# A change to a kernel

A Trainium2 kernel in raw Bass. Each change is traced through the code before it is run; then its result is given, and at the end why.

## The inputs

From the reference program:

~~~python
kernel_name = 'mk_adj_ffn_d2_adj_r2_fc4cd4'
~~~

The reference program's inputs, by name, type and shape:

~~~text
x: float32 [8, 1024, 128]
adj: float32 [8, 1024, 1024]
L0_gnn_W_w: float32 [128, 128]
L0_gnn_W_b: float32 [128]
L0_gnn_A: float32 [128, 128]
L0_gnn_gate_w: float32 [1, 256]
L0_gnn_gate_b: float32 [1]
L0_ffn_gamma: float32 [128]
L0_ffn_beta: float32 [128]
L0_ffn_Wr: float32 [128, 8]
L0_ffn_br: float32 [8]
L0_ffn_W1: float32 [8, 128, 256]
L0_ffn_b1: float32 [8, 256]
L0_ffn_W2: float32 [8, 256, 128]
L0_ffn_b2: float32 [8, 128]
L1_gnn_W: float32 [128, 128]
L1_gnn_b: float32 [128]
L1_gnn_alpha: float32 []
L1_ffn_Wr: float32 [128, 8]
L1_ffn_br: float32 [8]
L1_ffn_ln_g: float32 [8, 128]
L1_ffn_ln_b: float32 [8, 128]
L1_ffn_W1: float32 [8, 128, 512]
L1_ffn_b1: float32 [8, 512]
L1_ffn_W2: float32 [8, 512, 128]
L1_ffn_b2: float32 [8, 128]
~~~

## The kernel

This version passes the check below. Parts that the changes do not touch are left out, as marked.

~~~python
import concourse.bass as bass
from concourse import mybir
from contextlib import ExitStack
import numpy as np
P = 128
D = 128
NB = 8
T = 8
NODES = P * T
NTOK = NB * NODES
E = 8
TOPK = 2
HID = (256, 512)
CH = tuple(h // P for h in HID)
EPS = 1e-5
BIG = 3.0e38
TILE = 256
HALVES = TILE // P
NTILES = -(-((NTOK * TOPK + E * (TILE - 1)) // TILE) // 4) * 4
REGION = NTOK + TILE
SPARE = E * REGION
ZROWS = SPARE + (NTILES - NTOK * TOPK // TILE) * TILE
ROW = D + 2
NSPARE = (ZROWS - SPARE) // TILE
PADS = E + NSPARE
YROWS = NTOK * TOPK + PADS * TILE
WSCALE = 64.0
_WIDTHS = [
# ... lines 29 to 38 left out
NPARAM = _at
GROUPS = ((0, 3), (3, 6), (6, 8))
LN_STAT = ((T + 6, T + 8), (T + 6, T + 7))
LN_RATE = tuple(tuple(a + 4 for a in s) for s in LN_STAT)
LN_ALL = (LN_RATE[0], (LN_RATE[1][0], LN_RATE[1][1] + 2))
Y_ADDED = 2
CMB_GROUP, CMB_USED, CMB_ALL = (3, 1), (9, 3), (9 + 2 + T, 3)
R1_LOGITS, R1_GAP, R1_ALL = 1, (9, 10), (14, 15)
R2_BASE, R2_ALL = 6, 10
ZL_ALL = 4
NPREP = 9
def moe_gnn(nc, x, adj, params, w1_0, w2_0, w1_1, w2_1, out):
    f32, f16, i32, u32 = mybir.dt.float32, mybir.dt.float16, mybir.dt.int32, mybir.dt.uint32
    ALU, ACT, AX = mybir.AluOpType, mybir.ActivationFunctionType, mybir.AxisListType
    ds = bass.ds
    ctx = ExitStack()
    with ctx:
        def sb(name, shape, dt=f32):
            return ctx.enter_context(nc.sbuf_tensor(name, shape, dt))
        def sem(name):
            return ctx.enter_context(nc.semaphore(name))
        zq = [nc.dram_tensor(f"zq{l}", [ZROWS, ROW], f32).ap() for l in range(2)]
        yq = [nc.dram_tensor(f"yq{l}", [YROWS, D], f32).ap() for l in range(2)]
        xs = [nc.dram_tensor(f"xs{l}", [NTOK, D], f32).ap() for l in range(2)]
# ... lines 63 to 67 left out
        col = lambda name: par[:, COL[name][0]:COL[name][1]]
# ... lines 69 to 74 left out
        ident16 = sb("ident16", [P, P], f16)
# ... lines 76 to 79 left out
        xin = [sb(f"xin{i}", [P, T, D]) for i in range(2)]
# ... lines 81 to 86 left out
        dif = sb("dif", [P, T, D])
        x3 = [sb(f"x3_{i}", [P, T, D]) for i in range(2)]
# ... lines 89 to 105 left out
        M = sb("M", [P, T + 1, E], f16)
        pos, pp = sb("pos", [P, T, E]), sb("pp", [P, TOPK, T, E])
        alias = lambda buf, a, b: buf[:, :, :].rearrange("p a b -> p (a b)")[:, a:b]
        yflat = yin[:, :, :, :].rearrange("p a b c -> p (a b c)")
        zr = [yflat[:, i * HALVES * ROW:(i + 1) * HALVES * ROW].rearrange("p (s f) -> p s f", s=HALVES) for i in range(4)]
        ye = [alias(xin[0], i * HALVES * D, (i + 1) * HALVES * D).rearrange("p (s f) -> p s f", s=HALVES) for i in range(4)]
        wst = [alias(z, 0, 1024).rearrange("p (k n) -> p k n", k=2), zT[:, :].rearrange("p (k n) -> p k n", k=2)]
        padflat = alias(adjs[1], 0, PADS * HALVES * ROW)
        padrow = padflat.rearrange("p (k s f) -> p k s f", k=PADS, s=HALVES)
        ylast = [yin[:, :, :, :],
                 adjs[0][:, 0:2, :].rearrange("p a b -> p (a b)").rearrange("p (t k d) -> p t k d", t=T, k=TOPK)]
        h32 = [alias(n1[i], 0, 1024) for i in range(2)]
        h16 = [alias(dif, 0, 1024).bitcast(f16).rearrange("p (k n) -> p k n", k=2),
               alias(z, 0, 1024).bitcast(f16).rearrange("p (k n) -> p k n", k=2)]
        zTe = [hT[:, 256 * i:256 * i + 256].bitcast(f16) for i in range(2)]
        yT = [hT[:, 512 + 256 * i:768 + 256 * i] for i in range(2)]
        le = alias(n1[0], 0, NTILES * E).rearrange("p (i e) -> p i e", e=E)
# ... lines 123 to 125 left out
        ti = hT[:, 512:512 + 4 * NTILES].rearrange("p (k i) -> p k i", i=NTILES)
        bank = [ctx.enter_context(nc.psum_tensor(f"bank{i}", [P, 512], f32)) for i in range(8)]
        acc, trb, hb, pb = bank[0:2], bank[2:4], bank[4:6], bank[6:8]
        zt_ps = trb[0][:, 0:256].bitcast(f16)
        hid_ps = [[bank[0], bank[1]], [bank[4], bank[5]]]
        yT_ps, y_ps = pb[0], pb[1]
        s_par, s_prep, s_prepT, s_tab, s_tabc = (
            sem(n) for n in ("s_par", "s_prep", "s_prepT", "s_tab", "s_tabc"))
        class Layer:
            def __init__(self, l):
# ... lines 136 to 149 left out
                self.spare, self.pad_built = s("spare"), s("pad_built")
                self.w_in, self.w_hi, self.w_lo = [s("w_in0"), s("w_in1")], s("w_hi"), s("w_lo")
                self.b1_ps, self.b1_done = s("b1_ps"), s("b1_done")
                self.zr_in, self.y_st = [s(f"zr_in{i}") for i in range(4)], [s(f"y_st{i}") for i in range(4)]
                self.zt_ready, self.zt_done, self.hps, self.gelu = s("zt_ready"), s("zt_done"), s("hps"), s("gelu")
                self.hhi, self.h16 = s("hhi"), s("h16")
                self.yT_ps, self.yT_done, self.y_ps, self.y_done = s("yT_ps"), s("yT_done"), s("y_ps"), s("y_done")
        LY = [Layer(0), Layer(1)]
        f_in, f_sum, f_out = [sem("f_in0"), sem("f_in1")], sem("f_sum"), [sem("f_out0"), sem("f_out1")]
        f_add, s_tick = sem("f_add"), sem("s_tick")
        class Steps:
            def __init__(self, eng, s, per_call):
                self.eng, self.s, self.per = eng, s, per_call
            def begin(self, call):
                self.first, self.k = call * self.per, 0
            def put(self, ins):
                ins.then_inc(self.s, 1)
                self.k += 1
            def sync(self):
                self.eng.wait_ge(self.s, self.first + self.k)
            def link(self, ins):
                self.put(ins)
                self.sync()
            def end(self):
                assert self.k == self.per, (self.k, self.per)
        def batches(eng, step):
            step(0, 0, 0, 0)
            step(1, 0, 1, 1)
            with eng.Fori(1, NB // 2 - 1) as u:
                step(2 * u, u, 0, 2)
                step(2 * u + 1, u, 1, 3)
            step(NB - 2, NB // 2 - 1, 0, NB - 2)
            step(NB - 1, NB // 2 - 1, 1, NB - 1)
        def tiles(eng, step):
            for j in range(4):
                step(j, 0, j, j)
            with eng.Fori(1, NTILES // 4 - 1) as u:
                for j in range(4):
                    step(4 * u + j, u, j, 4 + j)
            for j in range(4):
                step(NTILES - 4 + j, NTILES // 4 - 1, j, NTILES - 4 + j)
        block = ctx.enter_context(nc.Block())
        @block.sync
        def _(sp):
            sp.dma_start(par[:, :], params).then_inc(s_par, 16)
            def load_x(l, b, u, j, least):
                y = LY[l]
                if least >= 2:
                    sp.wait_ge(y.cmb, CMB_ALL[l] * (b - 2) + CMB_USED[l])
                src = x_v if l == 0 else xs_v[0]
                sp.dma_start(xin[j][:, :, :], src[ds(b * P, P), :, :]).then_inc(y.x_in[j], 16)
                if l == 1:
                    if least >= 1:
                        sp.wait_ge(y.ln[0], LN_ALL[0][1] * (b - 1) + Y_ADDED)
                    sp.dma_start(yin[:, :, :, :], yq_v[0][ds(b * P, P), :, :, :]).then_inc(y.x_in[j], 16)
            def load_adj(l, b, u, j, least):
                y = LY[l]
                if least >= 2:
                    sp.wait_ge(y.acc_ready, 2 * b - 2)
                elif l == 1:
                    sp.wait_ge(LY[0].acc_ready, 2 * NB)
                for c in range(4):
                    sp.dma_start(adjs[j][:, 2 * c:2 * c + 2, :],
                                 adj[ds(b * T + 2 * c, 2), :, :].rearrange("t p i -> p t i")).then_inc(y.adj_in[j][c], 16)
            def store_x3(l, b, u, j, least):
                sp.wait_ge(LY[l].cmb, CMB_ALL[l] * (b + 1))
                sp.dma_start(xs_v[l][ds(b * P, P), :, :], x3[j][:, :, :]).then_inc(LY[l].x3_stored[j], 16)
            def graph(l):
                if l == 1:
                    for s in LY[0].y_st:
                        sp.wait_ge(s, 32 * (NTILES // 4))
                    for s in LY[0].x3_stored:
                        sp.wait_ge(s, 16 * (NB // 2))
                for b in range(2):
                    load_x(l, b, 0, b, b)
                    if l == 0:
                        load_adj(l, b, 0, b, b)
                def step(b, u, j, least):
                    if least < NB - 2:
                        load_adj(l, b + 2, u + 1, j, least + 2)
                        load_x(l, b + 2, u + 1, j, least + 2)
                    store_x3(l, b, u, j, least)
                batches(sp, step)
            def experts(l):
                y = LY[l]
                sp.wait_ge(s_tab, 3 * (l + 1))
                sp.wait_ge(y.pad_built, 2)
                for e in range(E):
                    first = sp.value_load(padtab[0:1, e:e + 1], min_val=e * REGION, max_val=e * REGION + NTOK)
                    sp.dma_start(zq[l][ds(first, TILE), :].rearrange("(s p) f -> p s f", p=P),
                                 padrow[:, e, :, :]).then_inc(y.pads, 16)
                for k in range(NSPARE):
                    sp.dma_start(zq[l][SPARE + k * TILE:SPARE + (k + 1) * TILE, :].rearrange("(s p) f -> p s f", p=P),
                                 padrow[:, E + k, :, :]).then_inc(y.spare, 16)
                sp.wait_ge(y.pads, 16 * E)
                for s in y.scat:
                    sp.wait_ge(s, 16 * TOPK * T * (NB // 2))
                def step(i, u, j, least):
                    row = sp.value_load(tab[0:1, 1, ds(i, 1)], min_val=0, max_val=ZROWS - TILE)
                    if least >= 4:
                        sp.wait_ge(y.y_st[j], 32 * u)
                    sp.dma_start(zr[j][:, :, :], zq[l][ds(row, TILE), :].rearrange("(s p) f -> p s f", p=P))\
                        .then_inc(y.zr_in[j], 16)
                    if l == 0 and least in (2, 3):
                        if least == 3:
                            sp.wait_ge(y.spare, 16 * NSPARE)
                        load_adj(1, least - 2, 0, least - 2, least - 2)
                for j in range(4):
                    step(j, 0, j, j)
                with sp.Fori(1, NTILES // 4 - 2) as u:
                    for j in range(4):
                        step(4 * u + j, u, j, 4 + j)
                sp.wait_ge(y.spare, 16 * NSPARE)
                for i in range(NTILES - NSPARE, NTILES):
                    step(i, i // 4, i % 4, i)
            graph(0)
            experts(0)
            graph(1)
            experts(1)
            for s in LY[1].y_st:
                sp.wait_ge(s, 32 * (NTILES // 4))
            for s in LY[1].x3_stored:
                sp.wait_ge(s, 16 * (NB // 2))
            def load_last(b, j):
                sp.dma_start(xin[j][:, :, :], xs_v[1][b * P:(b + 1) * P, :, :]).then_inc(f_in[j], 16)
                sp.dma_start(ylast[j], yq_v[1][b * P:(b + 1) * P, :, :, :]).then_inc(f_in[j], 16)
            load_last(0, 0)
            load_last(1, 1)
            for b in range(NB):
                j = b % 2
                sp.wait_ge(f_sum, b + 1)
                sp.dma_start(out_v[b * P:(b + 1) * P, :, :], xin[j][:, :, :]).then_inc(f_out[j], 16)
                if b + 2 < NB:
                    sp.wait_ge(f_out[j], 16 * (b // 2 + 1))
# ... lines 284 to 287 left out
        def _(act):
            def seeds(y, i, call, n, least):
                act.wait_ge(y.ln[i], LN_ALL[i][y.l] * call + LN_STAT[i][y.l])
                act.activation(ln_l[i][:, 0:n, :], ln_v[i][:, 0:n, :], ACT.Ln).then_inc(y.seed[i], 1)
                act.wait_ge(y.seed[i], 2 * call + 1)
                act.activation(ln_y[i][:, 0:n, :], ln_l[i][:, 0:n, :], ACT.Exp, scale=-0.5).then_inc(y.seed[i], 1)
            def normalise(y, i, call, dst, src):
                act.wait_ge(y.ln[i], LN_ALL[i][y.l] * call + LN_RATE[i][y.l])
                for t in range(T):
                    ins = act.activation(dst[:, t, :], src[:, t, :], ACT.Identity,
                                         bias=ln_m[i][:, t:t + 1], scale=ln_r[i][:, 0, t:t + 1])
                ins.then_inc(y.norm[i], 1)
            def ln1(l, n, j, least):
                y = LY[l]
                seeds(y, 0, n, 1, least)
                if least >= 2:
                    act.wait_ge(y.cmb, CMB_ALL[l] * (n - 2) + CMB_USED[l])
                normalise(y, 0, n, n1[j], xin[j])
            def t1_evac(l, n, least, hf):
                y = LY[l]
                if least >= 1 and hf == 0:
                    act.wait_ge(y.h_ready, 3 * n)
                act.wait_ge(y.t1_ready, 2 * n + hf + 1)
                act.activation(n1T[:, 512 * hf:512 * hf + 512], trb[hf][:, :], ACT.Copy).then_inc(y.t1_done, 1)
            def t2_evac(l, n, least, hf):
                y = LY[l]
                if least >= 1 and hf == 0:
                    act.wait_ge(y.lg_ready, n)
                act.wait_ge(y.t2_ready, 2 * n + hf + 1)
                act.activation(zT[:, 512 * hf:512 * hf + 512], trb[hf][:, :], ACT.Copy).then_inc(y.t2_done, 1)
            def acc_evac(l, b, least, hf):
                y = LY[l]
                act.wait_ge(y.acc_ready, 2 * b + hf + 1)
                if not (least == 0 and hf == 0):
                    act.wait_ge(y.hT_ready, 2 * b + hf)
                if l == 0:
                    act.activation(hpc[:, 0, :], acc[hf][:, :], ACT.Copy).then_inc(y.acc_done, 1)
                else:
                    act.activation(hpc[:, 0, :], acc[hf][:, :], ACT.Relu)
                    act.activation(hpc[:, 1, :], acc[hf][:, :], ACT.Relu, scale=-1.0).then_inc(y.acc_done, 1)
            def routing_exp(l, n):
                y = LY[l]
                act.wait_ge(y.r1, R1_ALL[l] * n + R1_GAP[l])
                act.activation(rt_e[:, :], rt_d[:, :], ACT.Exp).then_inc(y.rt_e, 1)
            def load_weights(l, e):
                j = e % 2
                act.dma_start(wst[j][:, 0, 0:HID[l]], w1_d[l][e]).then_inc(LY[l].w_in[j], 16)
                act.dma_start(wst[j][:, 1, 0:HID[l]], w2_d[l][e]).then_inc(LY[l].w_in[j], 16)
            def graph(l):
                y = LY[l]
                ln1(l, 0, 0, 0)
                ln1(l, 1, 1, 1)
                for hf in range(2):
                    t1_evac(l, 0, 0, hf)
                load_weights(l, 0)
                load_weights(l, 1)
                for e in range(E):
                    j = e % 2
                    act.wait_ge(y.w_in[j], 32 * (e // 2 + 1))
                    act.activation(w1q[l][:, e, 0, :], wst[j][:, 0, 0:HID[l]], ACT.Copy,
                                   scale=g64[:, l, e:e + 1]).then_inc(y.w_hi, 1)
                    act.activation(w2q[l][:, e, 0, :], wst[j][:, 1, 0:HID[l]], ACT.Copy,
                                   scale=WSCALE).then_inc(y.w_hi, 1)
                    if e + 2 < E:
                        act.wait_ge(y.w_hi, 2 * (e + 1))
                        act.wait_ge(y.w_lo, 2 * (e + 1))
                        act.wait_ge(y.b1_ps, e + 1)
                        load_weights(l, e + 2)
                def step(b, u, j, least):
                    acc_evac(l, b, least, 0)
                    if least < NB - 1:
                        for hf in range(2):
                            t1_evac(l, b + 1, least + 1, hf)
                    acc_evac(l, b, least, 1)
                    if least >= 1:
                        for hf in range(2):
                            t2_evac(l, b - 1, least - 1, hf)
                        routing_exp(l, b - 1)
                    if l == 0:
                        act.wait_ge(y.cmb, CMB_ALL[0] * b + CMB_USED[0])
                        act.activation(ge[:, :], gl[:, :], ACT.Exp, scale=-1.0).then_inc(y.gate_e, 1)
                    seeds(y, 1, b, 1 + l, least)
                    normalise(y, 1, b, z, x3[j])
                    act.wait_ge(y.norm[1], b + 1)
                    if least >= 2:
                        act.wait_ge(y.scat[j], 16 * TOPK * T * u)
                    act.activation(zrow16[j][:, :, 0, 0:D], z[:, :, :], ACT.Copy).then_inc(y.zhi, 1)
                    if least < NB - 2:
                        ln1(l, b + 2, j, least + 2)
                batches(act, step)
                for hf in range(2):
                    t2_evac(l, NB - 1, NB - 1, hf)
                routing_exp(l, NB - 1)
            def experts(l):
                y = LY[l]
                act.wait_ge(s_tab, 3 * (l + 1))
                def expert(i):
                    return act.value_load(tab[0:1, 0, ds(i, 1)], min_val=0, max_val=E - 1)
                def gelu(i, least):
                    e = expert(i)
                    k = least % 2
                    if least >= 2:
                        act.wait_ge(y.h16, i - 1)
                    for c in range(CH[l]):
                        if c % 2 == 0:
                            act.wait_ge(y.hps, CH[l] // 2 * i + c // 2 + 1)
                        ins = act.activation(h32[k][:, 256 * c:256 * c + 256],
                                             hid_ps[k][c // 2][:, 256 * (c % 2):256 * (c % 2) + 256], ACT.Gelu,
                                             bias=b1tab[l][:, ds(e * CH[l] + c, 1)], scale=1.0 / WSCALE)
                        if c % 2 == 1:
                            ins.then_inc(y.gelu, 1)
                def yt(i, least):
                    e = expert(i)
                    k = least % 2
                    act.wait_ge(y.yT_ps, i + 1)
                    if least >= 2:
                        act.wait_ge(y.y_ps, i - 1)
                    act.activation(yT[k], yT_ps[:, 0:TILE], ACT.Identity,
                                   bias=col(f"b2_{l}")[:, ds(e, 1)], scale=1.0 / WSCALE).then_inc(y.yT_done, 1)
                def step(i, u, j, least):
                    gelu(i, least)
                    if least >= 1:
                        yt(i - 1, least - 1)
                tiles(act, step)
                yt(NTILES - 1, NTILES - 1)
            act.wait_ge(s_par, 16)
            act.wait_ge(s_prep, NPREP)
            for l in range(2):
# ... lines 416 to 418 left out
        def _(pe):
            ident = col("ident_gate")[:, 0:P]
            def t1(l, n, least):
                y, j = LY[l], least % 2
                pe.wait_ge(y.norm[0], n + 1)
                for hf in range(2):
                    if least >= 1:
                        pe.wait_ge(y.t1_done, 2 * n - 1 + hf)
                    if least >= 3:
                        pe.wait_ge(y.t2_done, 2 * (n - 3) + hf + 1)
                    for t in range(4):
                        ins = pe.transpose(trb[hf][:, t * P:t * P + P], n1[j][:, 4 * hf + t, :], ident)
                    ins.then_inc(y.t1_ready, 1)
            def h_rows(l, n, least):
                y = LY[l]
                w = col(f"wt{l}")
                for g, (a, b) in enumerate(GROUPS):
                    pe.wait_ge(y.t1_done, 2 * n + (1 if g == 0 else 2))
                    if least >= 1 or g == 2:
                        pe.wait_ge(y.h_done, 3 * n + (g == 2))
# ... lines 439 to 508 left out
            def graph(l):
                y = LY[l]
                t1(l, 0, 0)
                h_rows(l, 0, 0)
                for e in range(E):
                    pe.wait_ge(y.w_in[e % 2], 32 * (e // 2 + 1))
                    beta = col("beta") if l == 0 else col("lnb")[:, e:e + 1]
                    for c in range(CH[l]):
                        k = e * CH[l] + c
                        ins = pe.matmul(pb[1][:, k:k + 1], wst[e % 2][:, 0, c * P:c * P + P], beta, start=True, stop=True)
                    ins.then_inc(y.b1_ps, 1)
                def step(b, u, j, least):
                    aggregate(l, b, u, least, 0)
                    if least < NB - 1:
                        t1(l, b + 1, least + 1)
                    aggregate(l, b, u, least, 1)
                    if least >= 1:
                        t2(l, b - 1, least - 1, least == NB - 1)
                    if least < NB - 1:
                        h_rows(l, b + 1, least + 1)
                    if least >= 1:
                        logits(l, b - 1, least - 1, least == NB - 1)
                    if least == 0:
                        pe.wait_ge(y.b1_done, 1)
                        pe.wait_ge(s_prep, NPREP + 1)
                    hp_rows(l, b, least)
                    if least >= 1:
                        ranks(l, b - 1, least - 1, least == NB - 1)
                batches(pe, step)
                t2(l, NB - 1, NB - 1, True)
                logits(l, NB - 1, NB - 1, True)
                ranks(l, NB - 1, NB - 1, True)
            def experts(l):
                y = LY[l]
                nb = CH[l] // 2
                pe.wait_ge(s_tab, 3 * (l + 1))
                def expert(i):
                    return pe.value_load(tab[0:1, 0, ds(i, 1)], min_val=0, max_val=E - 1)
                def turn(i, u, least):
                    j = least % 4
                    pe.wait_ge(y.zr_in[j], 16 * u + 16)
                    if least >= 1:
                        pe.wait_ge(y.zt_done, i)
                    rows = zr[j][:, :, :].bitcast(f16)
                    for k in range(2):
                        for s in range(HALVES):
                            ins = pe.transpose(zt_ps[:, (2 * k + s) * P:(2 * k + s + 1) * P],
                                               rows[:, s, k * D:k * D + D], ident16[:, :])
                    ins.then_inc(y.zt_ready, 1)
                def up(i, least):
                    k = least % 2
                    e = expert(i)
                    pe.wait_ge(y.zt_done, i + 1)
                    if least >= 2:
                        pe.wait_ge(y.gelu, nb * (i - 1))
                    for c in range(CH[l]):
                        o = hid_ps[k][c // 2][:, 256 * (c % 2):256 * (c % 2) + 256]
                        for n, (w, v) in enumerate(((0, 0), (0, 1), (1, 0))):
                            ins = pe.matmul(o, w1q[l][:, ds(e, 1), w, c * P:c * P + P],
                                            zTe[k][:, 256 * v:256 * v + 256], start=(n == 0), stop=(n == 2))
                        if c % 2 == 1:
                            ins.then_inc(y.hps, 1)
                def down(i, least):
                    k = least % 2
                    e = expert(i)
                    pe.wait_ge(y.h16, i + 1)
                    if least >= 1:
                        pe.wait_ge(y.yT_done, i)
                    for c in range(CH[l]):
                        for n, (w, v) in enumerate(((0, 0), (0, 1), (1, 0))):
                            ins = pe.matmul(yT_ps[:, 0:TILE], w2q[l][:, ds(e, 1), w, c * P:c * P + P],
                                            h16[k][:, v, 256 * c:256 * c + 256],
                                            start=(c == 0 and n == 0), stop=(c == CH[l] - 1 and n == 2))
                    ins.then_inc(y.yT_ps, 1)
                def turn_back(i, least):
                    k = least % 2
                    pe.wait_ge(y.yT_done, i + 1)
                    if least >= 1:
                        pe.wait_ge(y.y_done, i)
                    for s in range(HALVES):
                        ins = pe.transpose(y_ps[:, s * P:s * P + P], yT[k][:, s * P:s * P + P], ident)
                    ins.then_inc(y.y_ps, 1)
                turn(0, 0, 0)
                def step(i, u, j, least):
                    if least >= 2:
                        turn_back(i - 2, least - 2)
                    if least < NTILES - 1:
                        turn(i + 1, u + (j == 3), least + 1)
                    up(i, least)
                    if least >= 1:
                        down(i - 1, least - 1)
                tiles(pe, step)
                turn_back(NTILES - 2, NTILES - 2)
                down(NTILES - 1, NTILES - 1)
                turn_back(NTILES - 1, NTILES - 1)
            pe.wait_ge(s_par, 16)
            pe.wait_ge(s_prep, NPREP)
            pe.matmul(pb[0][:, 0:E], beta_b[:, :], col("wr0"), start=True, stop=True).then_inc(s_prepT, 1)
            for l in range(2):
                graph(l)
                experts(l)
        @block.vector
        def _(dve):
            V = nc.vector
# ... lines 613 to 649 left out
            def prepare():
                ops = [
                    V.tensor_copy(tri16[:, :], col("before")),
                    V.tensor_copy(ones16[:, :], col("ones")),
                    V.tensor_copy(ident16[:, :], col("ident_gate")[:, 0:P]),
                    V.tensor_scalar(gwr[:, :], col("wr0"), col("gamma"), None, ALU.mult),
                    V.tensor_scalar(beta_b[:, :], col("ones"), col("beta"), None, ALU.mult),
                    V.tensor_scalar(g64[:, 0, :], col("ones")[:, 0:E], col("gamma"), WSCALE, ALU.mult, ALU.mult),
                    V.tensor_scalar(g64[:, 1, :], col("lng"), WSCALE, None, ALU.mult),
                    V.tensor_scalar(nalpha[:, :], col("alpha"), -1.0, None, ALU.mult),
                    V.memset(M[:, :, :], 0.0),
                ]
                for ins in ops:
                    ins.then_inc(s_prep, 1)
                dve.wait_ge(s_prep, len(ops))
                assert len(ops) == NPREP
                dve.wait_ge(s_prepT, 1)
                tt_(br0f[:, :], pb[0][:, 0:E], col("br0"), ALU.add).then_inc(s_prep, 1)
                dve.wait_ge(s_prep, NPREP + 1)
            def graph(l):
# ... lines 670 to 673 left out
                W = D + 1 if l == 0 else D
                bias = col(f"bias{l}")
                def ln1_stats(n, u, j):
                    ln1.begin(n)
                    dve.wait_ge(y.x_in[j], (16 + 16 * l) * (u + 1))
                    if l == 1:
                        for k in range(TOPK):
                            ln1.link(tt_(xin[j][:, :, :], xin[j][:, :, :], yin[:, :, k, :], ALU.add))
                    statistics(y, 0, xin[j], ln1)
                def h_evac(n, least):
                    j = least % 2
                    if least >= 2:
                        dve.wait_ge(y.acc_ready, 2 * n - 2)
                    for g, (a, b) in enumerate(GROUPS):
                        dve.wait_ge(y.h_ready, 3 * n + g + 1)
                        src = hb[g % 2][:, 0:(b - a) * (D + 1)].rearrange("p (t w) -> p t w", w=D + 1)[:, :, 0:W]
                        tt_(h[j][:, a:b, 0:W], src, bt(bias, b - a), ALU.add).then_inc(y.h_done, 1)
                def hT_evac(b, hf):
                    dve.wait_ge(y.acc_done, 2 * b + hf + 1)
                    o = hT[:, 512 * hf:512 * hf + 512]
                    if l == 0:
                        ins = V.scalar_tensor_tensor(out=o, in0=hpc[:, 0, :], scalar=0.2, in1=hpc[:, 0, :],
                                                     op0=ALU.mult, op1=ALU.max)
                    else:
                        ins = V.scalar_tensor_tensor(out=o, in0=hpc[:, 1, :], scalar=nalpha[:, 0:1],
                                                     in1=hpc[:, 0, :], op0=ALU.mult, op1=ALU.add)
                    ins.then_inc(y.hT_ready, 1)
# ... lines 701 to 709 left out
                    def choose(src, m, oh):
                        r1.link(tt_(cand[:, :, :], src[:, :, :], bc(m[:, :], E), ALU.is_equal))
                        r1.link(tt_(cand[:, :, :], cand[:, :, :], bt(col("rev"), T), ALU.mult))
                        r1.link(V.tensor_reduce(c1[:, :], cand[:, :, :], AX.X, ALU.max))
                        r1.link(tt_(oh[:, :, :], bt(col("rev"), T), bc(c1[:, :], E), ALU.is_equal))
# ... lines 715 to 756 left out
                def gate(b, j):
                    dve.wait_ge(y.gate_e, b + 1)
                    cmb.link(V.tensor_scalar(gc[:, :], ge[:, :], 1.0, None, ALU.add))
                    cmb.link(V.reciprocal(gc[:, :], gc[:, :]))
                    for t in range(T):
                        cmb.put(V.scalar_tensor_tensor(out=x3[j][:, t, :], in0=dif[:, t, :], scalar=gc[:, t:t + 1],
                                                       in1=x3[j][:, t, :], op0=ALU.mult, op1=ALU.add))
                def rows(b, u, j):
                    zl.begin(b)
                    dve.wait_ge(y.zhi, b + 1)
                    zl.link(tt_(zrow16[j][:, :, 0, D:2 * D], z[:, :, :], zrow16[j][:, :, 0, 0:D], ALU.subtract))
                    zl.put(V.tensor_copy(zrow16[j][:, :, 1, 0:2 * D], zrow16[j][:, :, 0, 0:2 * D]))
                    zl.link(V.tensor_copy(zrowu[j][:, :, :, D], tid[:, :].rearrange("p (t k) -> p t k", k=TOPK)))
                    zl.put(V.tensor_scalar(tid[:, :], tid[:, :], float(NODES * TOPK), None, ALU.add))
                    zl.end()
# ... lines 772 to 789 left out
                def step(b, u, j, least):
                    hT_evac(b, 0)
                    hT_evac(b, 1)
                    if least < NB - 1:
                        h_evac(b + 1, least + 1)
                    if least >= 1:
                        route_1(b - 1)
                    combine(b, u, j, least)
                    if least >= 1:
                        route_2(b - 1, u, 1 - j)
                    if l == 0:
                        gate(b, j)
                    cmb.sync()
                    cmb.end()
                    ln2.begin(b)
                    statistics(y, 1, x3[j], ln2)
                    inverse_root(y, 1, b, least, ln2)
                    if least < NB - 2:
                        ln1_stats(b + 2, u + 1, j)
                    rows(b, u, j)
                    if least < NB - 2:
                        inverse_root(y, 0, b + 2, least + 2, ln1)
# ... lines 812 to 837 left out
            def experts(l):
                y = LY[l]
                nb = CH[l] // 2
                dve.wait_ge(s_tab, 3 * (l + 1))
                def z_evac(i, least):
                    k = least % 2
                    dve.wait_ge(y.zt_ready, i + 1)
                    if least >= 2:
                        dve.wait_ge(y.hps, nb * (i - 1))
                    V.tensor_copy(zTe[k], zt_ps).then_inc(y.zt_done, 1)
                def split(i, least):
                    k, n = least % 2, HID[l] * TILE // P
                    dve.wait_ge(y.gelu, nb * (i + 1))
                    if least >= 2:
                        dve.wait_ge(y.yT_ps, i - 1)
                    V.tensor_copy(h16[k][:, 0, 0:n], h32[k][:, 0:n]).then_inc(y.hhi, 1)
                    dve.wait_ge(y.hhi, i + 1)
                    tt_(h16[k][:, 1, 0:n], h32[k][:, 0:n], h16[k][:, 0, 0:n], ALU.subtract).then_inc(y.h16, 1)
                def y_evac(i, least):
                    j = least % 4
                    dve.wait_ge(y.y_ps, i + 1)
                    for s in range(HALVES):
                        ins = V.tensor_scalar(ye[j][:, s, :], y_ps[:, s * P:s * P + P], zr[j][:, s, D + 1:D + 2],
                                              None, ALU.mult)
                    ins.then_inc(y.y_done, 1)
                z_evac(0, 0)
                def step(i, u, j, least):
                    if least < NTILES - 1:
                        z_evac(i + 1, least + 1)
                    if least >= 1:
                        split(i - 1, least - 1)
                    if least >= 2:
                        y_evac(i - 2, least - 2)
                tiles(dve, step)
                y_evac(NTILES - 2, NTILES - 2)
                split(NTILES - 1, NTILES - 1)
                y_evac(NTILES - 1, NTILES - 1)
            dve.wait_ge(s_par, 16)
            prepare()
            for l in range(2):
# ... lines 878 to 880 left out
            for b in range(NB):
                j = b % 2
                dve.wait_ge(f_in[j], 32 * (b // 2 + 1))
                tt_(xin[j][:, :, :], xin[j][:, :, :], ylast[j][:, :, 0, :], ALU.add).then_inc(f_add, 1)
                dve.wait_ge(f_add, b + 1)
                tt_(xin[j][:, :, :], xin[j][:, :, :], ylast[j][:, :, 1, :], ALU.add).then_inc(f_sum, 1)
        @block.gpsimd
        def _(pool):
            def pass_on(call):
                pool.wait_ge(s_tick, call + 1)
                pool.tensor_tensor(tick[:, 2:3], tick[:, 0:1], tick[:, 1:2], ALU.add).then_inc(s_tick, 1)
            pool.wait_ge(s_par, 16)
            pool.memset(tick[:, :], 0.0).then_inc(s_tick, 1)
            pool.wait_ge(s_tick, 1)
            for l in range(2):
                y = LY[l]
                def send(b, u, j, least):
                    if least == NB - 1:
                        pool.wait_ge(y.acc_ready, 2 * NB)
                        pool.memset(padflat, 0.0).then_inc(y.pad_built, 1)
                        pool.wait_ge(y.pad_built, 1)
                        pool.tensor_copy(padrow[:, :, :, D].bitcast(u32),
                                         col("pad_dest").rearrange("p (k s) -> p k s", s=HALVES)).then_inc(y.pad_built, 1)
                    pool.wait_ge(y.zl, ZL_ALL * (b + 1))
                    pool.wait_ge(y.r2, R2_ALL * (b + 1))
                    pass_on(l * (NB + NTILES) + b)
                    for t in range(T):
                        for k in range(TOPK):
                            pool.indirect_dma_start(
                                out=zq[l], out_offset=bass.IndirectOffsetOnAxis(ap=idx[j][:, t, k:k + 1], axis=0),
                                in_=zrow[j][:, t, k, :], in_offset=None).then_inc(y.scat[j], 16)
                batches(pool, send)
                def give_back(i, u, j, least):
                    pool.wait_ge(y.y_done, i + 1)
                    pass_on(l * (NB + NTILES) + NB + i)
                    for s in range(HALVES):
                        pool.indirect_dma_start(
                            out=yq[l],
                            out_offset=bass.IndirectOffsetOnAxis(ap=zr[j][:, s, D:D + 1].bitcast(u32), axis=0),
                            in_=ye[j][:, s, :], in_offset=None).then_inc(y.y_st[j], 16)
                tiles(pool, give_back)
def _columns(**given):
    import numpy as _np
    a = _np.zeros((P, NPARAM), _np.float32)
    for name, v in given.items():
        lo, hi = COL[name]
        a[:, lo:hi] = v
    return a
def kernel(**inputs):
# ... lines 930 to 950 left out
        before=(p[:, None] < p[None, :]), ones=1.0, rev=E - _np.arange(E), region=_np.arange(E) * REGION,
# ... lines 952 to 957 left out
    down = lambda w, l: w.reshape(E, CH[l], P, D).transpose(0, 2, 1, 3).reshape(E, P, HID[l])
# ... lines 959 to 965 left out
    args = [nc.dram_tensor(k, v.shape, _mybir.dt.from_np(v.dtype), kind="ExternalInput").ap() for k, v in arrays.items()]
    out = nc.dram_tensor("out_dram", (NTOK, D), _mybir.dt.float32, kind="ExternalOutput").ap()
# ... lines 968 to 971 left out
~~~

## The check

Each version is built for the chip and then run in the instruction-level simulator with its race detector on. The run must end, and the outputs must be finite and agree with the reference within bounds. A version can fail by a data race, a semaphore race, a deadlock, NaN or inf, wrong values, a read of memory that it has not written, or a refusal by the build. The simulator fills memory that was never written with NaN and refuses most reads of bytes that still belong to an earlier tile.

## Change 1, to the kernel above

~~~diff
--- before.py
+++ after.py
@@ -16,7 +16,7 @@
 BIG = 3.0e38
 TILE = 256
 HALVES = TILE // P
-NTILES = -(-((NTOK * TOPK + E * (TILE - 1)) // TILE) // 4) * 4
+NTILES = -(-((NTOK * TOPK + E * (TILE - 1)) // TILE) // 8) * 8
 REGION = NTOK + TILE
 SPARE = E * REGION
 ZROWS = SPARE + (NTILES - NTOK * TOPK // TILE) * TILE
@@ -107,7 +107,8 @@
         pos, pp = sb("pos", [P, T, E]), sb("pp", [P, TOPK, T, E])
         alias = lambda buf, a, b: buf[:, :, :].rearrange("p a b -> p (a b)")[:, a:b]
         yflat = yin[:, :, :, :].rearrange("p a b c -> p (a b c)")
-        zr = [yflat[:, i * HALVES * ROW:(i + 1) * HALVES * ROW].rearrange("p (s f) -> p s f", s=HALVES) for i in range(4)]
+        zplace = [yflat[:, i * HALVES * ROW:(i + 1) * HALVES * ROW] for i in range(7)] + [alias(xin[1], 0, HALVES * ROW)]
+        zr = [a.rearrange("p (s f) -> p s f", s=HALVES) for a in zplace]
         ye = [alias(xin[0], i * HALVES * D, (i + 1) * HALVES * D).rearrange("p (s f) -> p s f", s=HALVES) for i in range(4)]
         wst = [alias(z, 0, 1024).rearrange("p (k n) -> p k n", k=2), zT[:, :].rearrange("p (k n) -> p k n", k=2)]
         padflat = alias(adjs[1], 0, PADS * HALVES * ROW)
@@ -115,8 +116,7 @@
         ylast = [yin[:, :, :, :],
                  adjs[0][:, 0:2, :].rearrange("p a b -> p (a b)").rearrange("p (t k d) -> p t k d", t=T, k=TOPK)]
         h32 = [alias(n1[i], 0, 1024) for i in range(2)]
-        h16 = [alias(dif, 0, 1024).bitcast(f16).rearrange("p (k n) -> p k n", k=2),
-               alias(z, 0, 1024).bitcast(f16).rearrange("p (k n) -> p k n", k=2)]
+        h16 = [alias(a, 0, 1024).bitcast(f16).rearrange("p (k n) -> p k n", k=2) for a in (dif, z, x3[0], x3[1])]
         zTe = [hT[:, 256 * i:256 * i + 256].bitcast(f16) for i in range(2)]
         yT = [hT[:, 512 + 256 * i:768 + 256 * i] for i in range(2)]
         le = alias(n1[0], 0, NTILES * E).rearrange("p (i e) -> p i e", e=E)
@@ -126,7 +126,7 @@
         ti = hT[:, 512:512 + 4 * NTILES].rearrange("p (k i) -> p k i", i=NTILES)
         bank = [ctx.enter_context(nc.psum_tensor(f"bank{i}", [P, 512], f32)) for i in range(8)]
         acc, trb, hb, pb = bank[0:2], bank[2:4], bank[4:6], bank[6:8]
-        zt_ps = trb[0][:, 0:256].bitcast(f16)
+        zt_ps = [a[:, 0:256].bitcast(f16) for a in trb]
         hid_ps = [[bank[0], bank[1]], [bank[4], bank[5]]]
         yT_ps, y_ps = pb[0], pb[1]
         s_par, s_prep, s_prepT, s_tab, s_tabc = (
@@ -150,11 +150,12 @@
                 self.spare, self.pad_built = s("spare"), s("pad_built")
                 self.w_in, self.w_hi, self.w_lo = [s("w_in0"), s("w_in1")], s("w_hi"), s("w_lo")
                 self.b1_ps, self.b1_done = s("b1_ps"), s("b1_done")
-                self.zr_in, self.y_st = [s(f"zr_in{i}") for i in range(4)], [s(f"y_st{i}") for i in range(4)]
                 self.zt_ready, self.zt_done, self.hps, self.gelu = s("zt_ready"), s("zt_done"), s("hps"), s("gelu")
                 self.hhi, self.h16 = s("hhi"), s("h16")
                 self.yT_ps, self.yT_done, self.y_ps, self.y_done = s("yT_ps"), s("yT_done"), s("y_ps"), s("y_done")
         LY = [Layer(0), Layer(1)]
+        zr_in, y_st = [sem(f"zr_in{i}") for i in range(8)], [sem(f"y_st{i}") for i in range(8)]
+        ROUNDS = NTILES // 8
         f_in, f_sum, f_out = [sem("f_in0"), sem("f_in1")], sem("f_sum"), [sem("f_out0"), sem("f_out1")]
         f_add, s_tick = sem("f_add"), sem("s_tick")
         class Steps:
@@ -180,14 +181,20 @@
                 step(2 * u + 1, u, 1, 3)
             step(NB - 2, NB // 2 - 1, 0, NB - 2)
             step(NB - 1, NB // 2 - 1, 1, NB - 1)
-        def tiles(eng, step):
-            for j in range(4):
-                step(j, 0, j, j)
-            with eng.Fori(1, NTILES // 4 - 1) as u:
-                for j in range(4):
-                    step(4 * u + j, u, j, 4 + j)
-            for j in range(4):
-                step(NTILES - 4 + j, NTILES // 4 - 1, j, NTILES - 4 + j)
+        def tiles(eng, step, expert=None):
+            def run(first, u, least):
+                e = []
+                if expert is not None:
+                    e = [expert(first - 1), expert(first - 2)] if least else [None, None]
+                for j in range(8):
+                    if expert is not None:
+                        e = [expert(first + j)] + e[0:2]
+                    step(first + j, u, j, least + j, e)
+                return e
+            run(0, 0, 0)
+            with eng.Fori(1, NTILES // 8 - 1) as u:
+                run(8 * u, u, 8)
+            return run(NTILES - 8, NTILES // 8 - 1, NTILES - 8)
         block = ctx.enter_context(nc.Block())
         @block.sync
         def _(sp):
@@ -216,8 +223,8 @@
                 sp.dma_start(xs_v[l][ds(b * P, P), :, :], x3[j][:, :, :]).then_inc(LY[l].x3_stored[j], 16)
             def graph(l):
                 if l == 1:
-                    for s in LY[0].y_st:
-                        sp.wait_ge(s, 32 * (NTILES // 4))
+                    for s in y_st:
+                        sp.wait_ge(s, 32 * ROUNDS)
                     for s in LY[0].x3_stored:
                         sp.wait_ge(s, 16 * (NB // 2))
                 for b in range(2):
@@ -244,30 +251,28 @@
                 sp.wait_ge(y.pads, 16 * E)
                 for s in y.scat:
                     sp.wait_ge(s, 16 * TOPK * T * (NB // 2))
-                def step(i, u, j, least):
+                for s in y.x3_stored:
+                    sp.wait_ge(s, 16 * (NB // 2))
+                def step(i, u, j, least, e):
                     row = sp.value_load(tab[0:1, 1, ds(i, 1)], min_val=0, max_val=ZROWS - TILE)
-                    if least >= 4:
-                        sp.wait_ge(y.y_st[j], 32 * u)
+                    if least >= 8:
+                        sp.wait_ge(y_st[j], 32 * (ROUNDS * l + u))
+                    if least == NTILES - NSPARE:
+                        sp.wait_ge(y.spare, 16 * NSPARE)
                     sp.dma_start(zr[j][:, :, :], zq[l][ds(row, TILE), :].rearrange("(s p) f -> p s f", p=P))\
-                        .then_inc(y.zr_in[j], 16)
-                    if l == 0 and least in (2, 3):
-                        if least == 3:
+                        .then_inc(zr_in[j], 16)
+                    if l == 0 and least in (6, 7):
+                        if least == 6:
                             sp.wait_ge(y.spare, 16 * NSPARE)
-                        load_adj(1, least - 2, 0, least - 2, least - 2)
-                for j in range(4):
-                    step(j, 0, j, j)
-                with sp.Fori(1, NTILES // 4 - 2) as u:
-                    for j in range(4):
-                        step(4 * u + j, u, j, 4 + j)
-                sp.wait_ge(y.spare, 16 * NSPARE)
-                for i in range(NTILES - NSPARE, NTILES):
-                    step(i, i // 4, i % 4, i)
+                        load_adj(1, least - 6, 0, least - 6, least - 6)
+                assert NSPARE <= 8
+                tiles(sp, step)
             graph(0)
             experts(0)
             graph(1)
             experts(1)
-            for s in LY[1].y_st:
-                sp.wait_ge(s, 32 * (NTILES // 4))
+            for s in y_st:
+                sp.wait_ge(s, 32 * 2 * ROUNDS)
             for s in LY[1].x3_stored:
                 sp.wait_ge(s, 16 * (NB // 2))
             def load_last(b, j):
@@ -383,8 +388,7 @@
                 act.wait_ge(s_tab, 3 * (l + 1))
                 def expert(i):
                     return act.value_load(tab[0:1, 0, ds(i, 1)], min_val=0, max_val=E - 1)
-                def gelu(i, least):
-                    e = expert(i)
+                def gelu(i, e, least):
                     k = least % 2
                     if least >= 2:
                         act.wait_ge(y.h16, i - 1)
@@ -396,20 +400,17 @@
                                              bias=b1tab[l][:, ds(e * CH[l] + c, 1)], scale=1.0 / WSCALE)
                         if c % 2 == 1:
                             ins.then_inc(y.gelu, 1)
-                def yt(i, least):
-                    e = expert(i)
-                    k = least % 2
+                def yt(i, e, least):
                     act.wait_ge(y.yT_ps, i + 1)
+                    act.activation(yT[least % 2], yT_ps[:, 0:TILE], ACT.Identity,
+                                   bias=col(f"b2_{l}")[:, ds(e, 1)], scale=1.0 / WSCALE).then_inc(y.yT_done, 1)
+                def step(i, u, j, least, e):
+                    gelu(i, e[0], least)
                     if least >= 2:
-                        act.wait_ge(y.y_ps, i - 1)
-                    act.activation(yT[k], yT_ps[:, 0:TILE], ACT.Identity,
-                                   bias=col(f"b2_{l}")[:, ds(e, 1)], scale=1.0 / WSCALE).then_inc(y.yT_done, 1)
-                def step(i, u, j, least):
-                    gelu(i, least)
-                    if least >= 1:
-                        yt(i - 1, least - 1)
-                tiles(act, step)
-                yt(NTILES - 1, NTILES - 1)
+                        yt(i - 2, e[2], least - 2)
+                e = tiles(act, step, expert)
+                yt(NTILES - 2, e[1], NTILES - 2)
+                yt(NTILES - 1, e[0], NTILES - 1)
             act.wait_ge(s_par, 16)
             act.wait_ge(s_prep, NPREP)
             for l in range(2):
@@ -545,19 +546,16 @@
                 def expert(i):
                     return pe.value_load(tab[0:1, 0, ds(i, 1)], min_val=0, max_val=E - 1)
                 def turn(i, u, least):
-                    j = least % 4
-                    pe.wait_ge(y.zr_in[j], 16 * u + 16)
-                    if least >= 1:
-                        pe.wait_ge(y.zt_done, i)
+                    j, k = least % 8, least % 2
+                    pe.wait_ge(zr_in[j], 16 * (ROUNDS * l + u + 1))
                     rows = zr[j][:, :, :].bitcast(f16)
-                    for k in range(2):
+                    for v in range(2):
                         for s in range(HALVES):
-                            ins = pe.transpose(zt_ps[:, (2 * k + s) * P:(2 * k + s + 1) * P],
-                                               rows[:, s, k * D:k * D + D], ident16[:, :])
+                            ins = pe.transpose(zt_ps[k][:, (2 * v + s) * P:(2 * v + s + 1) * P],
+                                               rows[:, s, v * D:v * D + D], ident16[:, :])
                     ins.then_inc(y.zt_ready, 1)
-                def up(i, least):
+                def up(i, e, least):
                     k = least % 2
-                    e = expert(i)
                     pe.wait_ge(y.zt_done, i + 1)
                     if least >= 2:
                         pe.wait_ge(y.gelu, nb * (i - 1))
@@ -568,12 +566,9 @@
                                             zTe[k][:, 256 * v:256 * v + 256], start=(n == 0), stop=(n == 2))
                         if c % 2 == 1:
                             ins.then_inc(y.hps, 1)
-                def down(i, least):
-                    k = least % 2
-                    e = expert(i)
+                def down(i, e, least):
+                    k = least % 4
                     pe.wait_ge(y.h16, i + 1)
-                    if least >= 1:
-                        pe.wait_ge(y.yT_done, i)
                     for c in range(CH[l]):
                         for n, (w, v) in enumerate(((0, 0), (0, 1), (1, 0))):
                             ins = pe.matmul(yT_ps[:, 0:TILE], w2q[l][:, ds(e, 1), w, c * P:c * P + P],
@@ -589,17 +584,19 @@
                         ins = pe.transpose(y_ps[:, s * P:s * P + P], yT[k][:, s * P:s * P + P], ident)
                     ins.then_inc(y.y_ps, 1)
                 turn(0, 0, 0)
-                def step(i, u, j, least):
+                def step(i, u, j, least, e):
+                    if least < NTILES - 1:
+                        turn(i + 1, u + (j == 7), least + 1)
+                    up(i, e[0], least)
+                    if least >= 3:
+                        turn_back(i - 3, least - 3)
                     if least >= 2:
-                        turn_back(i - 2, least - 2)
-                    if least < NTILES - 1:
-                        turn(i + 1, u + (j == 3), least + 1)
-                    up(i, least)
-                    if least >= 1:
-                        down(i - 1, least - 1)
-                tiles(pe, step)
+                        down(i - 2, e[2], least - 2)
+                e = tiles(pe, step, expert)
+                turn_back(NTILES - 3, NTILES - 3)
+                down(NTILES - 2, e[1], NTILES - 2)
                 turn_back(NTILES - 2, NTILES - 2)
-                down(NTILES - 1, NTILES - 1)
+                down(NTILES - 1, e[0], NTILES - 1)
                 turn_back(NTILES - 1, NTILES - 1)
             pe.wait_ge(s_par, 16)
             pe.wait_ge(s_prep, NPREP)
@@ -844,34 +841,36 @@
                     dve.wait_ge(y.zt_ready, i + 1)
                     if least >= 2:
                         dve.wait_ge(y.hps, nb * (i - 1))
-                    V.tensor_copy(zTe[k], zt_ps).then_inc(y.zt_done, 1)
+                    V.tensor_copy(zTe[k], zt_ps[k]).then_inc(y.zt_done, 1)
                 def split(i, least):
                     k, n = least % 2, HID[l] * TILE // P
+                    o = h16[least % 4]
                     dve.wait_ge(y.gelu, nb * (i + 1))
-                    if least >= 2:
-                        dve.wait_ge(y.yT_ps, i - 1)
-                    V.tensor_copy(h16[k][:, 0, 0:n], h32[k][:, 0:n]).then_inc(y.hhi, 1)
+                    V.tensor_copy(o[:, 0, 0:n], h32[k][:, 0:n]).then_inc(y.hhi, 1)
                     dve.wait_ge(y.hhi, i + 1)
-                    tt_(h16[k][:, 1, 0:n], h32[k][:, 0:n], h16[k][:, 0, 0:n], ALU.subtract).then_inc(y.h16, 1)
-                def y_evac(i, least):
+                    tt_(o[:, 1, 0:n], h32[k][:, 0:n], o[:, 0, 0:n], ALU.subtract).then_inc(y.h16, 1)
+                def y_evac(i, u, least):
                     j = least % 4
                     dve.wait_ge(y.y_ps, i + 1)
+                    if least >= 4:
+                        dve.wait_ge(y_st[(least - 4) % 8], 32 * (ROUNDS * l + u + 1))
                     for s in range(HALVES):
-                        ins = V.tensor_scalar(ye[j][:, s, :], y_ps[:, s * P:s * P + P], zr[j][:, s, D + 1:D + 2],
-                                              None, ALU.mult)
+                        ins = V.tensor_scalar(ye[j][:, s, :], y_ps[:, s * P:s * P + P],
+                                              zr[least % 8][:, s, D + 1:D + 2], None, ALU.mult)
                     ins.then_inc(y.y_done, 1)
                 z_evac(0, 0)
-                def step(i, u, j, least):
+                def step(i, u, j, least, e):
                     if least < NTILES - 1:
                         z_evac(i + 1, least + 1)
                     if least >= 1:
                         split(i - 1, least - 1)
-                    if least >= 2:
-                        y_evac(i - 2, least - 2)
+                    if least >= 3:
+                        y_evac(i - 3, u - (j < 7), least - 3)
                 tiles(dve, step)
-                y_evac(NTILES - 2, NTILES - 2)
+                y_evac(NTILES - 3, (NTILES - 7) // 8, NTILES - 3)
                 split(NTILES - 1, NTILES - 1)
-                y_evac(NTILES - 1, NTILES - 1)
+                y_evac(NTILES - 2, (NTILES - 6) // 8, NTILES - 2)
+                y_evac(NTILES - 1, (NTILES - 5) // 8, NTILES - 1)
             dve.wait_ge(s_par, 16)
             prepare()
             for l in range(2):
@@ -910,14 +909,14 @@
                                 out=zq[l], out_offset=bass.IndirectOffsetOnAxis(ap=idx[j][:, t, k:k + 1], axis=0),
                                 in_=zrow[j][:, t, k, :], in_offset=None).then_inc(y.scat[j], 16)
                 batches(pool, send)
-                def give_back(i, u, j, least):
+                def give_back(i, u, j, least, e):
                     pool.wait_ge(y.y_done, i + 1)
                     pass_on(l * (NB + NTILES) + NB + i)
                     for s in range(HALVES):
                         pool.indirect_dma_start(
                             out=yq[l],
                             out_offset=bass.IndirectOffsetOnAxis(ap=zr[j][:, s, D:D + 1].bitcast(u32), axis=0),
-                            in_=ye[j][:, s, :], in_offset=None).then_inc(y.y_st[j], 16)
+                            in_=ye[j % 4][:, s, :], in_offset=None).then_inc(y_st[j], 16)
                 tiles(pool, give_back)
 def _columns(**given):
     import numpy as _np
~~~

### Trace

1. Hunks in order.
- `NTILES` is rounded to 8.
- `zr` grows to 8 places: seven in `yin`, the eighth in `xin[1]`.
- `h16` grows to 4 places: `dif`, `z`, `x3[0]`, `x3[1]`.
- `zt_ps` becomes banks 2 and 3.
- `zr_in`, `y_st`: 8 each, shared by both layers; `ROUNDS`.
- `tiles` unrolls by 8 and loads `e = [expert(i), expert(i-1), expert(i-2)]`.
- SP: new `y_st` counts, an `x3_stored` wait, moved `spare` waits and `load_adj(1, ..)`.
- ACT: `yt` lags by 2 and loses `wait_ge(y.y_ps, i - 1)`.
- PE: `turn` loses its `zt_done` wait, `down` its `yT_done` wait; new step order.
- DVE: `split` loses its `yT_ps` wait; `y_evac` gains a `y_st` wait.
- Pool: reads `ye[j % 4]`, increments `y_st[j]`.

2. Constants. (16384 + 2040) // 256 = 71, rounded to 72 by 4 and by 8. ROUNDS = 9, NSPARE = 8, the loop is u = 1..7. Seven places of 2·130 = 260 words end at 1820, inside the 2048 words of `yin`. Semaphores: 16 removed, 16 added.

3. Shared counts. Each slot takes 9 loads (16 each) and 9 give-backs (32 each) per layer. `turn(8)` from step 7 has u = 0 + 1 and waits `zr_in[0]` ≥ 32, the second load. Layer 1 `turn(0)` waits 16·10 = 160, the first load of that layer. SP at tile 8 waits `y_st[0]` ≥ 32, tile 0's give-back; layer 1, tile 71: 32·(9+8) = 544, tile 63's. The closing waits 288 and 576 are the totals. Can an increment of a later tile meet these waits? The give-back of tile i+8 needs its load, which waits for tile i's full count, so each value has one source.

4. `y_evac` wait. It needs the round of tile n−4 = i−7 = 8u + j − 7: round u for j = 7, u−1 otherwise, which is `u - (j < 7)`. Step 7: n = 4, `y_st[0]` ≥ 32. Step 8: least−3 = 5, `y_st[1]` ≥ 32. Tail n = 69: tile 65, slot 1, 65 // 8 = 8, count 288 in layer 0. This guards `ye[n % 4]` against the give-back still reading it. The residues of `least - 3` mod 8 match i−3 in the loop.

5. `zr` reuse. Readers of slot j are `turn`, `y_evac` and the give-back's offsets. The give-back waits `y_done` i+1, which follows `y_ps`, a later PE completion than `turn(i)`. So `y_st[j]` covers all three.

6. `zt_ps[k]` without the `zt_done` wait. `turn(i+1)` overwrites the bank that `z_evac(i-1)` read. The previous PE step ran `up(i-1)` with `wait_ge(y.zt_done, i)`, which is that copy's completion. `turn(1)` is the first use of bank 3. Meanwhile `z_evac(i)` reads the other bank, so no bank is shared. Is bank 3 free at `turn(1)`? Its last reader is ACT's `t2_evac(NB-1, 1)`, which writes `zT`; `logits` is the likely consumer but is left out. `turn(1)` sits behind `s_tab`, the gate that bank 2 has as well.

7. `down` without `yT_done`. PE step i: `turn_back(i-3)` waits `yT_done` ≥ i−2, meaning `yt(i-3)` has finished reading `yT_ps`; `down(i-2)` then overwrites it. Step 2 `down(0)` is the first. Tail: `turn_back(69)`, `down(70)`, `turn_back(70)`, `down(71)` keeps that pairing.

8. `yt` without `y_ps`. `yt(n)` writes `yT[n % 2]`, last read by `turn_back(n-2)` in step n+1. `yt(n)` waits `yT_ps` ≥ n+1, attached to the last matmul of `down(n)` in step n+2. The Trainium skill, "TensorE: Matmul & The Clock Gate", states that a transpose is a matmul and that matmuls start and end in program order, so the earlier transposes are complete.

9. `split` without `yT_ps`. `split(n)` writes `h16[n % 4]`, last read by `down(n-4)` in PE step n−2. `split(n)` waits `gelu` ≥ nb(n+1), which waits `hps` from `up(n)` in PE step n, later in the same order. `down(n)` still waits `h16` ≥ n+1 before reading, and both halves `0:n` are written each time.

10. `h16[2]`, `h16[3]` in `x3`. The stores `store_x3` read `x3[j]`. SP now waits `x3_stored` ≥ 64 before any `zr` load; `split(2)` follows `zr_in` → `turn` → `z_evac` → `up` → `gelu`. ACT's `normalise` of `x3` comes earlier on ACT than the `zhi` increment that leads to `scat`, also awaited by SP. Layer 1's `combine` writes `x3` (left out) after DVE's last `y_evac`, which waits for `turn_back(71)`, behind every `down`.

11. `zr[7]` in `xin[1]`. Earlier readers: statistics, `normalise` and `combine` of batch 7. The load of tile 7 follows the `scat` wait, which needs `zl` of batch 7, behind `cmb.sync()` on DVE; ACT's `normalise` precedes `norm[0]`, `t1` and the rest of batch 7. Afterwards `load_x(1, 1)` and `load_last(1, 1)` overwrite `xin[1]` only after all eight `y_st` reach their totals. `ye` lies in `xin[0]`, apart from it.

12. Spare waits. Pad stores read `padrow` in `adjs[1]`. `load_adj(1, 1)` at least = 7 follows the `spare` wait at 6 and the `pads` wait. Layer 1 waits `spare` at least = 64, the same tile as before.

13. Deadlock? PE step i needs `zt_done` i+1 (DVE step i−1), `gelu(i-2)`, `yt(i-3)` (ACT step i−1, needing `down(i-3)` of PE step i−1), `y_evac(i-4)` (DVE step i−1) and `split(i-2)`. DVE step i needs `turn(i+1)`, `gelu(i-1)`, `turn_back(i-3)` of PE step i, and give-back i−7. ACT step i needs `split(i-2)`, `up(i)` and `down(i-2)`. `turn(i+1)` needs give-back i−7, from DVE step i−4. Every edge points to an earlier position. DVE tail: `y_evac(69)`, `split(71)`, `y_evac(70)`: PE's `turn_back(70)` needs `yt(70)` and `y_evac(69)` only, then `down(71)` finds `split(71)`. No cycle forms.

14. Expert indices. Step j holds `[e(i), e(i-1), e(i-2)]`; at first = 0 the `None` entries are used only for least < 2, where `e[2]` is not read. The returned list is `[71, 70, 69]`, so `e[1]` and `e[0]` fit tiles 70 and 71. Each run reloads its own leading values, so none crosses the loop edge.

15. Registers. Each run now issues 10 `value_load`s on PE and ACT against 8 per body before; three runs give 30 against about 24 per layer. SP issues 24 plus 8 against 24. Whether values are freed after use is the builder's matter, and the Trainium skill does not say how many registers exist. This stays open as a possible refusal.

16. Weighing. No printed line leads to a fault. The riskiest new access is `split` writing into `x3[0]`, closed by `sp.wait_ge(s, 16 * (NB // 2))` on `x3_stored`; next are steps 8 and 9, which rest on PE completion order. The open risks are a register refusal and a detector that does not credit PE order. The version is expected to pass.

Verdict before the run: it passes the check (chance of passing: 69 in 100).

### Result

The version passed the check.

## Why change 1 passed

A near version failed with a data race:

~~~text
PsumBankConflict: PSUM bank conflict (core 0): PE WRITE(bank7) and the earlier DVE READ(bank7) both use PSUM bank 7, partitions 0-31, and nothing orders them: the earlier instruction is DVE instruction #761 and engine PE is only synchronized with DVE instructions through #757.
[cut]
~~~

From that version to this one:

~~~diff
--- before.py
+++ after.py
@@ -129,5 +129,5 @@
         zt_ps = [a[:, 0:256].bitcast(f16) for a in trb]
         hid_ps = [[bank[0], bank[1]], [bank[4], bank[5]]]
-        yT_ps, y_ps = pb[0], [pb[1][:, 0:TILE], pb[1][:, TILE:2 * TILE]]
+        yT_ps, y_ps = pb[0], pb[1]
         s_par, s_prep, s_prepT, s_tab, s_tabc = (
             sem(n) for n in ("s_par", "s_prep", "s_prepT", "s_tab", "s_tabc"))
@@ -579,8 +579,8 @@
                     k = least % 2
                     pe.wait_ge(y.yT_done, i + 1)
-                    if least >= 2:
-                        pe.wait_ge(y.y_done, i - 1)
+                    if least >= 1:
+                        pe.wait_ge(y.y_done, i)
                     for s in range(HALVES):
-                        ins = pe.transpose(y_ps[k][:, s * P:s * P + P], yT[k][:, s * P:s * P + P], ident)
+                        ins = pe.transpose(y_ps[:, s * P:s * P + P], yT[k][:, s * P:s * P + P], ident)
                     ins.then_inc(y.y_ps, 1)
                 turn(0, 0, 0)
@@ -856,5 +856,5 @@
                         dve.wait_ge(y_st[(least - 4) % 8], 32 * (ROUNDS * l + u + 1))
                     for s in range(HALVES):
-                        ins = V.tensor_scalar(ye[j][:, s, :], y_ps[least % 2][:, s * P:s * P + P],
+                        ins = V.tensor_scalar(ye[j][:, s, :], y_ps[:, s * P:s * P + P],
                                               zr[least % 8][:, s, D + 1:D + 2], None, ALU.mult)
                     ins.then_inc(y.y_done, 1)
~~~

It holds because every removed wait is covered by a remaining one, and one kept wait protects bank 7. `y_ps` is `pb[1]`, which is `bank[7]`. PE's `turn_back(i)` writes it, and DVE's `y_evac` reads it. The line `pe.wait_ge(y.y_done, i)` for `least >= 1` holds those transposes until `y_evac(i-1)` has completed. The next reader, `y_evac(i)`, waits `y_ps` ≥ i+1, so the two engines alternate on the bank.

The near version split bank 7 into two halves of `TILE` = 256 columns and relaxed the wait to `pe.wait_ge(y.y_done, i - 1)` for `least >= 2`. That covers only `y_evac(i-2)`. `turn_back(i)` could then write `y_ps[k]` while `y_evac(i-1)` was still reading the other half. The message reports a PE write and an earlier DVE read of bank 7, partitions 0-31, with PE synchronized only through DVE #757 while the read is #761. It names no functions, but the two versions differ only in the lines of `y_ps`, `turn_back` and `y_evac`, so the pair is `turn_back(i)` and `y_evac(i-1)`.

The deciding rule comes from the Trainium skill, "PSUM — Partial Sum Buffer": two engines on one bank and quadrant collide even at disjoint columns, with an error status and wrong read data. The message agrees. The doubling of `zt_ps` is sound under the same rule because its two places are in different banks, 2 and 3.

On a chip. No chip run of this version is shown, and a pass in the simulator leaves that open.

The trace in hindsight. No single step decided it; steps 3 to 10 closed the removed waits and the new counts. Step 15 is false in "Each run now issues 10" and "three runs give 30": the first run has `least` = 0 and starts from `[None, None]`, so it issues 8 and the three runs give 8 + 10 + 10 = 28. No step examined bank 7 as a hazard; step 13 listed the `y_done` wait only as a deadlock edge. The pass settles the register doubt of step 15 and shows that the detector accepted steps 8 and 9. Steps 6, 10 and 11 rested partly on left-out lines (`logits`, `combine`).

To carry over. When a PSUM buffer between PE and another engine is doubled so that a wait can be relaxed or dropped, check that the two places are different banks; two column halves of one bank still need the writer to wait for the most recent reader.
